# A change to a kernel

A Trainium2 kernel in raw Bass. Each change is traced through the code before it is run; then its result is given, and at the end why.

## The inputs

From the reference program:

~~~python
kernel_name = 'mk_gnn_ffn_d2_gnn_r16_11a3be'
~~~

The reference program's inputs, by name, type and shape:

~~~text
x: float32 [3125, 256]
src: int32 [53125]
dst: int32 [53125]
L0_gnn_Wq: float32 [256, 256]
L0_gnn_bq: float32 [256]
L0_gnn_Wk: float32 [256, 256]
L0_gnn_bk: float32 [256]
L0_gnn_Wv: float32 [256, 256]
L0_gnn_bv: float32 [256]
L0_gnn_Wp: float32 [256, 256]
L0_gnn_bp: float32 [256]
L0_gnn_ln_g: float32 [256]
L0_gnn_ln_b: float32 [256]
L0_gnn_W1: float32 [1024, 256]
L0_gnn_b1: float32 [1024]
L0_gnn_W2: float32 [256, 1024]
L0_gnn_b2: float32 [256]
L0_ffn_Wg: float32 [256, 8]
L0_ffn_bg: float32 [8]
L0_ffn_W1: float32 [8, 256, 1024]
L0_ffn_b1: float32 [8, 1024]
L0_ffn_W2: float32 [8, 1024, 256]
L0_ffn_b2: float32 [8, 256]
L1_gnn_W1: float32 [256, 512]
L1_gnn_a_src1: float32 [4, 128]
L1_gnn_a_dst1: float32 [4, 128]
L1_gnn_b1: float32 [512]
L1_gnn_W2: float32 [512, 512]
L1_gnn_a_src2: float32 [4, 128]
L1_gnn_a_dst2: float32 [4, 128]
L1_gnn_b2: float32 [512]
L1_gnn_W3: float32 [512, 256]
L1_gnn_a_src3: float32 [1, 256]
L1_gnn_a_dst3: float32 [1, 256]
L1_gnn_b3: float32 [256]
L1_gnn_M1: float32 [256, 256]
L1_gnn_mb1: float32 [256]
L1_gnn_M2: float32 [256, 128]
L1_gnn_mb2: float32 [128]
L1_gnn_M3: float32 [128, 256]
L1_gnn_mb3: float32 [256]
L1_ffn_Wr: float32 [256, 8]
L1_ffn_br: float32 [8]
L1_ffn_ln_g: float32 [8, 256]
L1_ffn_ln_b: float32 [8, 256]
L1_ffn_W1: float32 [8, 256, 1024]
L1_ffn_b1: float32 [8, 1024]
L1_ffn_W2: float32 [8, 1024, 256]
L1_ffn_b2: float32 [8, 256]
~~~

## The kernel

This version passes the check below. Parts that the changes do not touch are left out, as marked.

~~~python
from contextlib import ExitStack
import numpy as np
import concourse.bass as bass
from concourse import mybir
F32, BF16, I32, U32 = mybir.dt.float32, mybir.dt.bfloat16, mybir.dt.int32, mybir.dt.uint32
ALU = mybir.AluOpType
ACT = mybir.ActivationFunctionType
AX = mybir.AxisListType
P = 128
N, C, EDGES = 3125, 256, 53125
TILES = -(-N // P)
LAST = N - (TILES - 1) * P
PAIRS = -(-EDGES // (2 * P))
ITEMS = PAIRS + TILES - 1
SUBS = 2 * ITEMS
SUBP = -(-SUBS // P) * P
BLK = SUBP // P
GB = PAIRS // 2
NOWHERE = 4000
BIG = 1.0e30
# ... lines 21 to 27 stand in the diff
    def __init__(self, eng, sem):
        self.eng, self.sem, self.base, self.local, self.per, self.start, self.turns = eng, sem, 0, 0, None, 0, 0
    def loop(self, turns, per):
        self.start, self.per, self.turns = self.base + self.local, per, turns
        return self
    def at(self, t):
        self.base, self.local = self.start + t * self.per, 0
    def over(self):
        self.base, self.local = self.start + self.turns * self.per, 0
    def mark(self, ins):
        self.local += 1
        assert self.per is None or self.local <= self.per or isinstance(self.base, int), "chain"
        ins.then_inc(self.sem, 1)
    def wait(self):
        self.eng.wait_ge(self.sem, self.base + self.local)
    def __call__(self, ins):
        self.mark(ins)
        self.wait()
    def full(self):
        assert self.local == self.per, (self.local, self.per)
def apart(ph, eng):
    eng.sem_inc(ph.passes, 1)
def ready(t, slots=2):
    return t + slots + 1
def free(t):
    return t + 1
def sweep(eng, n, step):
    with eng.Fori(0, n // 2) as i:
        step(2 * i, 0)
# ... lines 57 to 63 stand in the diff
        for j in order:
# ... lines 65 to 70 stand in the diff
        turn(2 * i, 0, n)
        turn(2 * i, 1, n)
    done = (n - depth) // 2 * 2
    for r in range(n - done):
        turn(done, r, n - done)
def ringed(eng, n, ring, steps):
    assert n % ring == 0
    depth = len(steps) - 1
    steps = [s if s else (lambda t, r, i: None) for s in steps]
    def turn(base, i, r, limit):
        for j, step in enumerate(steps):
            d = r + depth - j
            if d >= 0 and d < limit:
                step(base + d, d % ring, i + d // ring)
# ... lines 85 to 91 left out
class Kit:
    def __init__(self, nc, ctx, ins, out):
        self.nc, self.ctx, self.ins, self.out = nc, ctx, ins, out
        sb, dram = self.sb, self.dram
        self.ps = [ctx.enter_context(nc.psum_tensor(f"ps{i}", [P, 512], F32)) for i in range(8)]
        self.ident = sb("ident", [P, P], F32)
        self.ones = sb("ones", [P, P], F32)
        self.before = sb("before", [P, P], F32)
# ... lines 100 to 103 left out
        self.acc = sb("acc", [P, TILES, ACCW], F32)
# ... lines 105 to 108 left out
        self.is_last = sb("is_last", [P, SUBP], F32)
        self.dst_rows = dram("dst_rows", [SUBP, P], BF16)
        self.src_rows = dram("src_rows", [SUBP, P], BF16)
        self.key_rows = dram("key_rows", [SUBP + 1, P], F32)
        self.off_rows = dram("off_rows", [SUBP, P], F32)
# ... lines 114 to 121 stand in the diff
        return self.nc.dram_tensor(name, shape, dt, kind="Internal").ap()
class Phase:
    def __init__(self, k, name):
        self.k, self.name, self.ctx, self.sems = k, name, ExitStack(), []
        self.passes = self.sem("passes")
# ... lines 127 to 132 left out
    def sem(self, name):
        self.sems.append(self.k.nc.alloc_semaphore(name=f"{self.name}_{name}"))
        return self.sems[-1]
    def sb(self, name, shape, dt=F32):
        return self.ctx.enter_context(self.k.nc.sbuf_tensor(f"{self.name}_{name}", shape, dt))
    def block(self):
        return self.ctx.enter_context(self.k.nc.Block())
def wide(row):
    return row.rearrange("(a c) -> a c", a=1).to_broadcast([P, row.shape[0]])
def phase_constants(k, rstd, shift):
    nc = k.nc
    with Phase(k, "const") as ph:
        cleared, base, link = ph.sem("cleared"), ph.sem("base"), ph.sem("link")
# ... lines 146 to 171 left out
        def _(sp):
# ... lines 173 to 177 left out
            sp.dma_start(k.x[0:LAST, TILES - 1, :], k.ins["x"][(TILES - 1) * P:N, :]).then_inc(loaded[-1], 16)
            sp.wait_ge(loaded[-1], 32)
def phase_items(k):
    nc = k.nc
    tail = EDGES - (PAIRS - 1) * 2 * P
    with Phase(k, "items") as ph:
# ... lines 184 to 187 left out
        turn = ph.sb("turn", [P, 1])
# ... lines 189 to 201 left out
        fed, made, link, stored, rows_out = ph.sem("fed"), ph.sem("made"), ph.sem("link"), ph.sem("stored"), ph.sem("rows_out")
# ... lines 203 to 213 left out
        def _(sp):
# ... lines 215 to 222 left out
            for tab, pad in ((k.dst_rows, padb), (k.src_rows, padb), (k.off_rows, padf)):
                sp.dma_start(tab[SUBS:SUBP, :], pad[0:SUBP - SUBS, :]).then_inc(stored, 16)
            sp.dma_start(k.key_rows[SUBS:SUBP + 1, :], padf[0:SUBP + 1 - SUBS, :]).then_inc(stored, 16)
            sp.wait_ge(rows_out, 2)
            for b, (k0, m) in enumerate(kb):
                for tab, tile in ((k.dst_rows, off_b), (k.src_rows, lo_b), (k.off_rows, offs), (k.key_rows, keys)):
                    sp.dma_start(tab[2 * k0:2 * (k0 + m), :].rearrange("(g s) e -> g (s e)", s=2), tile[0:m, b, :]).then_inc(stored, 16)
            sp.wait_ge(stored, 16 * 12)
        @block.tensor
        def _(pe):
            pe.wait_ge(fed, 1)
            for b in range(2):
                mm = nc.tensor.matmul(k.ps[0][0:TILES - 1, 0:1], passed[0:GB, b, :], k.ones[0:GB, 0:1],
                                      start=(b == 0), stop=(b == 1))
            mm.then_inc(made, 1)
            pe.wait_ge(fed, 2)
            nc.tensor.matmul(k.ps[1][:, 0:ITEMS], k.ones[0:TILES - 1, :], stepped[0:TILES - 1, :], start=True, stop=True)
            for b, (k0, m) in enumerate(kb):
                mm = nc.tensor.matmul(k.ps[2 + b][0:m, 0:1], stepped[0:TILES - 1, k0:k0 + m], k.ones[0:TILES - 1, 0:1],
# ... lines 242 to 244 left out
            for a, arr in enumerate((dst, src)):
                for s in range(2):
                    for b in range(2):
                        mm = nc.tensor.matmul(k.ps[4 + 2 * a + s][:, 0:ITEMS], arr[0:GB, b, s * P:(s + 1) * P],
# ... lines 249 to 251 left out
            for a, arr in enumerate((dst, src)):
                for q, (k0, m) in enumerate(kb):
                    for b in range(2):
                        mm = nc.tensor.matmul(k.ps[[0, 1][a]][0:m, q * 256:q * 256 + 256], sel[0:GB, b, k0:k0 + m],
# ... lines 256 to 310 left out
        self.k, self.src, self.eps, self.rstd, self.shift = k, src, eps, rstd, shift
        self.stats, self.mv, self.both = ph.sb("stats", [P, 5, 6]), ph.sb("mv", [P, 5, 2]), ph.sb("both", [P, TILES, 2])
        self.var_ready, self.root_ready = ph.sem("var_ready"), ph.sem("root_ready")
    def tiles(self, v, c, t0):
        for j in range(5):
            c.mark(v.bn_stats(self.stats[:, j:j + 1, :], self.src[:, t0 + j:t0 + j + 1, 0:C]))
        c.wait()
        for j in range(5):
            c.mark(v.bn_aggr(self.both[:, t0 + j, :], self.stats[:, j, :]))
        c.wait()
# ... lines 321 to 333 left out
        link = ph.sem("link")
# ... lines 335 to 356 left out
def phase_dense(k, name, kb, outs, stage, per_stage, evac, per_evac, loads=(), sb=(), stores=(), exps=None, evac_act=None, ahead=None):
    nc = k.nc
    with Phase(k, name) as ph:
        ph.buf = {n: ph.sb(n, shape, dt) for n, shape, dt in sb}
# ... lines 361 to 363 left out
        staged, turned, copied, made, taken, act_taken = (
            ph.sem(s) for s in ("staged", "turned", "copied", "made", "taken", "act_taken"))
        link_s, link_e, stored = ph.sem("link_s"), ph.sem("link_e"), ph.sem("stored")
        ph.capped, ph.exped, ph.summed, ph.divided = (ph.sem(s) for s in ("capped", "exped", "summed", "divided"))
        pst = [k.ps[0], k.ps[1]]
        pso = [[k.ps[2 + s * len(outs) + j] for j in range(len(outs))] for s in range(2)]
# ... lines 370 to 372 left out
        def _(sp):
# ... lines 374 to 382 left out
            if stores:
                sp.wait_ge(stored, 16 * len(stores))
        @block.vector
        def _(dve):
            dve.sem_inc(staged, 2)
            dve.sem_inc(taken, 2)
            cs = Chain(dve, link_s).loop(TILES, per_stage)
            ce = Chain(dve, link_e).loop(TILES, per_evac)
            if loads:
                dve.wait_ge(loaded, 16 * len(loads))
            def stage_step(t, slot):
                dve.wait_ge(turned, free(t))
                cs.at(t)
                stage(ph, t, slot, staged_tile[:, slot, :], cs).then_inc(staged, 1)
                cs.full()
            def evac_step(t, slot):
                dve.wait_ge(made, ready(t))
                ce.at(t)
                evac(ph, t, slot, pso[slot], ce).then_inc(taken, 1)
                ce.full()
            ph.dve = dve
            if ahead:
                first, second = (lambda t, slot, f=f: f(ph, t, slot) for f in ahead)
# ... lines 406 to 409 left out
        def _(act):
            act.sem_inc(copied, 2)
            def copy_step(t, slot):
                act.wait_ge(turned, ready(t))
                act.wait_ge(made, free(t))
                nc.scalar.copy(turned_tile[:, slot, :], pst[slot][:, 0:kb * P]).then_inc(copied, 1)
# ... lines 416 to 418 left out
            def evac_step(t, slot):
                act.wait_ge(made, ready(t))
                evac_act(t, pso[slot]).then_inc(act_taken, 1)
# ... lines 422 to 425 left out
        def _(pe):
            pe.sem_inc(turned, 2)
            pe.sem_inc(made, 2)
            if loads:
                pe.wait_ge(loaded, 16 * len(loads))
            def turn_step(t, slot):
                pe.wait_ge(staged, ready(t))
                pe.wait_ge(copied, free(t))
                for b in range(kb):
                    mm = nc.tensor.transpose(pst[slot][:, b * P:(b + 1) * P], staged_tile[:, slot, b * P:(b + 1) * P],
                                             k.ident[:])
                mm.then_inc(turned, 1)
            def product_step(t, slot):
                pe.wait_ge(copied, ready(t))
                pe.wait_ge(taken, free(t))
                if evac_act:
                    pe.wait_ge(act_taken, free(t))
                for j, (w, width) in enumerate(outs):
                    wt = ph.buf[w] if isinstance(w, str) else w
                    for b in range(kb):
                        mm = nc.tensor.matmul(pso[slot][j][:, 0:width], turned_tile[:, slot, b * P:(b + 1) * P],
                                              wt[:, b, 0:width], start=(b == 0), stop=(b == kb - 1))
                mm.then_inc(made, 1)
# ... lines 449 to 451 left out
def stage_normed(k, src, rstd, shift):
    def stage(ph, t, slot, dst, c):
# ... lines 454 to 456 left out
def row(buf, t, a, b):
    return buf[:, bass.ds(t, 1), a:b].rearrange("p a c -> p (a c)")
# ... lines 459 to 463 left out
def phase_qkv(k, rstd, shift):
# ... lines 465 to 469 left out
    phase_dense(
        k, "qkv", 2, [("wq", C), ("wkv", 2 * C)], stage_normed(k, k.x, rstd, shift), 0, evac, 1,
        sb=[("wq", [P, 2, C], F32), ("wkv", [P, 2, 2 * C], F32), ("bq", [P, C], F32), ("bkv", [P, 2 * C], F32)],
        loads=[("wq", weights(a["L0_gnn_Wq"])), ("wkv", weights(a["L0_gnn_Wkv"])),
               ("bq", wide(a["L0_gnn_bq"])), ("bkv", wide(a["L0_gnn_bkv"]))],
        stores=tile_stores(k.kv_table, k.acc, 2 * C))
def load_batches(sp, used, credits, tables, row_in, between=lambda: None):
# ... lines 477 to 483 left out
        for slot in range(2):
            sp.wait_ge(used, i * 8 + (4 * slot + 4 + credits))
            load(2 * i + (2 + slot), slot)
def phase_attention_edges(k):
    nc = k.nc
    RING = 8
    S = 4
    W = C + HEADS0
    with Phase(k, "edges0") as ph:
        rows = ph.sb("rows", [P, RING, 2, 2 * C])
        index = ph.sb("index", [P, RING, 2], I32)
        dst_row = ph.sb("dst_row", [P, 2, 4 * 256], BF16)
        minus_p, one_col, warm = ph.sb("minus_p", [P, 1]), ph.sb("one_col", [P, 1]), ph.sb("warm", [P, 1])
        hot_t = ph.sb("hot_t", [P, S, 256])
        hot = ph.sb("hot", [P, S, 2 * P])
        prod = ph.sb("prod", [P, 2, 2 * C])
# ... lines 500 to 506 stand in the diff
        row_in = [ph.sem(f"row_in{s}") for s in range(2)]
        hot_t_made, q_made, multiplied, reduced, clipped, exped, hot_made, weighted, summed, added = (
            ph.sem(s) for s in ("hot_t_made", "q_made", "multiplied", "reduced", "clipped", "exped", "hot_made",
                                "weighted", "summed", "added"))
        link_a, link_h = ph.sem("link_a"), ph.sem("link_h")
        psq, pso = k.ps[0:S], k.ps[S:2 * S]
        block = ph.block()
        @block.sync
        def _(sp):
            def clear_routed():
                sp.wait_ge(consts, 3)
                for j in range(ZERO_DMAS):
                    sp.dma_start(k.routed_in[j * P * per:(j + 1) * P * per, :].rearrange("(p r) c -> p (r c)", p=P),
                                 zero[:]).then_inc(zero_in, 16)
            load_batches(sp, hot_t_made, S, [(k.dst_rows, dst_row)], row_in, clear_routed)
            sp.wait_ge(zero_in, 16 * ZERO_DMAS)
        @block.gpsimd
        def _(pool):
            def gather(t, r, i):
# ... lines 526 to 531 left out
                if isinstance(t, int) and t == 1:
                    nc.gpsimd.memset(k.acc[:, :, 0:W], 0.0).then_inc(cleared, 1)
# ... lines 534 to 539 left out
        def _(act):
# ... lines 541 to 543 left out
            def one_hot_t(t, r, i):
                act.wait_ge(row_in[r // 4], (i + 1) * 16)
                act.wait_ge(q_made, free(t))
                act.activation(hot_t[:, r % S, :], dst_row[:, r // 4, r % 4 * 256:(r % 4 + 1) * 256], ACT.Abs,
                               bias=minus_p[:, 0:1]).then_inc(link_a, 1)
# ... lines 549 to 551 left out
            def exps(t, r, i):
                act.wait_ge(clipped, ready(t, S))
                act.wait_ge(summed, free(t))
                act.activation(out_rows[:, r % S, :, C:W], score[:, r % S, :].rearrange("p (s h) -> p s h", s=2),
                               ACT.Exp).then_inc(exped, 1)
            def one_hot(t, r, i):
                for s in range(2):
                    last = act.activation(hot[:, r % S, s * P:(s + 1) * P], k.iota_row[:, 0:P], ACT.Abs,
                                          bias=k.dst_in[:, bass.ds(2 * t + s, 1)], scale=-1.0)
                last.then_inc(link_h, 1)
# ... lines 562 to 571 left out
        def _(pe):
            pe.sem_inc(q_made, S)
            pe.sem_inc(summed, S)
            def q_of_edges(t, r, i):
                n = pe.value_load(k.item_tile[0:1, bass.ds(t, 1)], min_val=0, max_val=TILES - 1)
                pe.wait_ge(hot_t_made, ready(t, S))
                pe.wait_ge(multiplied, free(t))
                for s in range(2):
                    mm = nc.tensor.matmul(psq[r % S][:, s * C:(s + 1) * C], hot_t[:, r % S, s * P:(s + 1) * P],
                                          row(k.h, n, 0, C), start=True, stop=True)
                mm.then_inc(q_made, 1)
            def sums(t, r, i):
                pe.wait_ge(weighted, ready(t, S))
                pe.wait_ge(exped, ready(t, S))
                pe.wait_ge(hot_made, ready(t, S))
                pe.wait_ge(added, free(t))
                for s in range(2):
                    mm = nc.tensor.matmul(pso[r % S][:, 0:W], hot[:, r % S, s * P:(s + 1) * P], out_rows[:, r % S, s, :],
                                          start=(s == 0), stop=(s == 1))
                mm.then_inc(summed, 1)
            ringed(pe, ITEMS, RING, [q_of_edges, None, None, None, None, sums])
        @block.vector
        def _(dve):
# ... lines 595 to 597 left out
            v.tensor_scalar(minus_p[:], k.iota_p[:], -1.0, None, ALU.mult).then_inc(consts, 1)
            for s in (multiplied, reduced, clipped, weighted, added):
                dve.sem_inc(s, S)
            def stage_index(t, r):
                v.tensor_copy(index[:, r, :], k.src_of[:, bass.ds(2 * t, 2)]).then_inc(indexed, 1)
            def multiply(t, r, i):
                dve.wait_ge(gathered[r], (i + 1) * 32)
                dve.wait_ge(q_made, ready(t, S))
                dve.wait_ge(reduced, t + S - 1)
                v.tensor_tensor(prod[:, r % 2, :], psq[r % S][:, 0:2 * C], rows[:, r, :, 0:C], ALU.mult).then_inc(multiplied, 1)
            def reduce(t, r, i):
                dve.wait_ge(multiplied, ready(t, S))
                dve.wait_ge(exped, free(t))
                v.tensor_reduce(score[:, r % S, :], prod[:, r % 2, :].rearrange("p (g d) -> p g d", d=HD0), AX.X, ALU.add
                                ).then_inc(reduced, 1)
            def clip(t, r, i):
                dve.wait_ge(reduced, ready(t, S))
                v.tensor_scalar(score[:, r % S, :], score[:, r % S, :], 10.0, -10.0, ALU.min, ALU.max).then_inc(clipped, 1)
            def weigh(t, r, i):
                dve.wait_ge(summed, free(t))
                dve.wait_ge(exped, ready(t, S))
# ... lines 619 to 622 left out
            def add(t, r, i):
                n = dve.value_load(k.item_tile[0:1, bass.ds(t, 1)], min_val=0, max_val=TILES - 1)
                dve.wait_ge(weighted, ready(t, S))
                stage_index(t + RING, r)
                dve.wait_ge(summed, ready(t, S))
# ... lines 628 to 636 left out
def phase_attention_out(k, rstd, shift):
    nc, a = k.nc, k.ins
    def stage(ph, t, slot, dst, c):
# ... lines 640 to 642 left out
        return v.tensor_tensor(dst.rearrange("p (h d) -> p h d", d=HD0),
                               row(k.acc, t, 0, C).rearrange("p (h d) -> p h d", d=HD0),
                               den[:, slot, :].rearrange("p (h o) -> p h o", o=1).to_broadcast([P, HEADS0, HD0]), ALU.mult)
    def evac(ph, t, slot, ps, c):
        v, feat = nc.vector, ph.buf["feat"]
        c(v.tensor_scalar(feat[:, slot, :], row(k.x, t, 0, C), rstd[:, bass.ds(t, 1)], shift[:, bass.ds(t, 1)],
                          ALU.mult, ALU.add))
        c(v.tensor_tensor(feat[:, slot, :], feat[:, slot, :], ph.buf["bp"][:], ALU.add))
        return v.tensor_tensor(row(k.h, t, 0, C), ps[0][:, 0:C], feat[:, slot, :], ALU.add)
    phase_dense(k, "proj", 2, [("wp", C)], stage, 2, evac, 2,
                sb=[("wp", [P, 2, C], F32), ("bp", [P, C], F32), ("den", [P, 2, HEADS0], F32), ("feat", [P, 2, C], F32)],
                loads=[("wp", weights(a["L0_gnn_Wp"])), ("bp", wide(a["L0_gnn_bp"]))])
# ... lines 655 to 743 stand in the diff
                sp.dma_start(dst, src).then_inc(f.weights_in, 16)
# ... lines 745 to 775 stand in the diff
            return ctx.enter_context(k.nc.sbuf_tensor(f"{name}_{n}", shape, dt))
        self.logits = sb("logits", [P, TILES, EXPERTS], F32)
        self.share = sb("share", [P, TILES, 2], F32)
        self.place = sb("place", [P, TILES, 2], I32)
        self.expert = sb("expert", [P, 64], I32)
def phase_gate(k, name, r, wg, bg, rstd, shift):
    nc = k.nc
    def stage(ph, t, slot, dst, c):
        for d in (row(k.h, t, 0, C), dst):
            last = nc.vector.tensor_scalar(d, row(k.x, t, 0, C), rstd[:, bass.ds(t, 1)], shift[:, bass.ds(t, 1)],
                                           ALU.mult, ALU.add)
        return last
    def evac(ph, t, slot, ps, c):
        return nc.vector.tensor_tensor(row(r.logits, t, 0, EXPERTS), ps[0][:, 0:EXPERTS], ph.buf["bg"][:], ALU.add)
    phase_dense(k, name, 2, [("wg", EXPERTS)], stage, 0, evac, 0,
                sb=[("wg", [P, 2, EXPERTS], F32), ("bg", [P, EXPERTS], F32)],
                loads=[("wg", weights(wg)), ("bg", wide(bg))])
def phase_route(k, name, r):
    nc = k.nc
    TE = TILES * EXPERTS
    with Phase(k, name) as ph:
# ... lines 797 to 799 left out
        which = ph.sb("which", [P, TILES, 2])
        both, incl, pos, tmp = (ph.sb(n, [P, TILES, EXPERTS]) for n in ("both", "incl", "pos", "tmp"))
# ... lines 802 to 804 left out
        count, tiles_f, ends = (ph.sb(n, [P, EXPERTS]) for n in ("count", "tiles_f", "ends"))
        count_i = ph.sb("count_i", [P, EXPERTS], I32)
        placef = ph.sb("placef", [P, TILES, 2])
        of_tile = ph.sb("of_tile", [P, 2, 64])
        link, diff, exped, masked, counted, placed = (ph.sem(s) for s in ("link", "diff", "exped", "masked", "counted", "placed"))
# ... lines 810 to 822 left out
        def _(dve):
# ... lines 824 to 839 left out
            c(v.tensor_tensor(both[:], both[:], real[:].rearrange("p (t a) -> p t a", a=1).to_broadcast([P, TILES, EXPERTS]), ALU.mult))
# ... lines 841 to 845 left out
            v.tensor_tensor(r.share[:, :, 1], r1[:], e2[:], ALU.mult)
            dve.wait_ge(counted, 1)
            total = k.ps[1][:, 0:TE].rearrange("p (t e) -> p t e", e=EXPERTS)
            inner = k.ps[0][:, 0:TE].rearrange("p (t e) -> p t e", e=EXPERTS)
            dve.wait_ge(zeroed, 1)
            for e in range(EXPERTS):
                c.mark(v.tensor_tensor_scan(incl[:, :, e], total[:, :, e], zero[:, 0:TILES], 0.0, ALU.add, ALU.add))
# ... lines 853 to 865 stand in the diff
                c(v.tensor_reduce(placef[:, :, j], tmp[:], AX.X, ALU.add))
            c(v.tensor_copy(r.place[:], placef[:]))
            dve.sem_inc(placed, 1)
            c(v.tensor_scalar(of_tile[:, 0, :], k.iota_row[:, 0:64], ends[:, 0:1], None, ALU.is_ge))
            for e in range(1, EXPERTS - 1):
                c(v.scalar_tensor_tensor(of_tile[:, e % 2, :], k.iota_row[:, 0:64], ends[:, e:e + 1], of_tile[:, (e - 1) % 2, :],
                                         ALU.is_ge, ALU.add))
            v.tensor_copy(r.expert[:], of_tile[:, (EXPERTS - 2) % 2, :])
        @block.gpsimd
        def _(pool):
            pool.wait_ge(placed, 1)
            for t in range(TILES):
                m = P if t < TILES - 1 else LAST
                for j in range(2):
                    nc.gpsimd.indirect_dma_start(k.routed_in, bass.IndirectOffsetOnAxis(ap=r.place[0:m, t, j:j + 1], axis=0),
                                                 k.h[0:m, t, 0:C], None).then_inc(scattered, 16)
            pool.wait_ge(scattered, 16 * 2 * TILES)
# ... lines 883 to 944 stand in the diff
def phase_combine(k, name, r, rstd, shift, last):
    nc = k.nc
    RING = 8
    with Phase(k, name) as ph:
        got = ph.sb("got", [P, RING, C])
        gathered = [ph.sem(f"gathered{i}") for i in range(RING)]
        added, link, stored = ph.sem("added"), ph.sem("link"), ph.sem("stored")
        m = None if last else Moments(k, ph, k.x, 1e-5, rstd, shift)
        block = ph.block()
        steps = [(t, j) for t in range(TILES) for j in range(2)]
# ... lines 955 to 964 left out
        def _(dve):
            v, c = nc.vector, Chain(dve, link)
            for i, (t, j) in enumerate(steps):
# ... lines 968 to 971 left out
                v.scalar_tensor_tensor(k.x[0:m_, t, :], got[0:m_, i % RING, :], r.share[0:m_, t, j:j + 1], k.x[0:m_, t, :],
                                       ALU.mult, ALU.add).then_inc(added, 1)
# ... lines 974 to 983 left out
        def _(sp):
            if last:
                for g in range(TILES // 5):
                    n = 5 if g < TILES // 5 - 1 else 4
                    sp.wait_ge(added, 2 * (5 * g + n))
                    sp.dma_start(k.out[5 * g * P:(5 * g + n) * P, :].rearrange("(t p) c -> p t c", p=P),
                                 k.x[:, 5 * g:5 * g + n, :]).then_inc(stored, 16)
                sp.wait_ge(added, 2 * TILES)
                sp.dma_start(k.out[(TILES - 1) * P:N, :], k.x[0:LAST, TILES - 1, :]).then_inc(stored, 16)
                sp.wait_ge(stored, 16 * (TILES // 5 + 1))
# ... lines 994 to 1002 left out
        def sb(n, shape):
            return ctx.enter_context(k.nc.sbuf_tensor(f"span_{n}", shape, BF16))
# ... lines 1005 to 1007 left out
        self.tail = sb("tail", [P, BLK, P])
        self.in_item = sb("in_item", [P, BLK, P])
        self.carry = sb("carry", [4, SUBP + 1])
        self.down = sb("down", [4, SUBP])
        self.up = sb("up", [4, SUBP])
def phase_spans(k, s, layers):
    nc = k.nc
    flat, at, parts = k.h[:].rearrange("p t c -> p (t c)"), 0, []
    def take(*shape):
# ... lines 1017 to 1023 left out
    with Phase(k, "spans") as ph:
        key, off = ph.sb("key", [P, BLK, P]), ph.sb("off", [P, BLK, P])
        first_next = ph.sb("first_next", [P, BLK])
        first, last_ = ph.sb("first", [4, SUBP + 1]), ph.sb("last", [4, SUBP + 1])
        same, low = ph.sb("same", [P, BLK, P]), ph.sb("low", [P, BLK, P])
        loaded, link, flagged, turned = ph.sem("loaded"), ph.sem("link"), ph.sem("flagged"), ph.sem("turned")
# ... lines 1030 to 1032 left out
        def _(sp):
# ... lines 1034 to 1041 left out
            for w, vecs, _, wt, av in parts:
                sp.dma_start(wt, weights(w)).then_inc(w_loaded, 16)
                for i, vec in enumerate(vecs):
                    sp.dma_start(av[:, i, :], wide(vec.rearrange("h d -> (h d)"))).then_inc(w_loaded, 16)
# ... lines 1046 to 1048 left out
        def _(dve):
# ... lines 1050 to 1083 left out
            for w, (vec, _), wa, wt, av in parts:
                heads, width = vec.shape
# ... lines 1086 to 1104 left out
        self.rows = buf["shared"][:, 0:ring * 2 * self.W].rearrange("p (r s w) -> p r s w", s=2, w=self.W)
# ... lines 1106 to 1113 left out
def phase_gat_dense(k, g, kb, w, wa, ahead, stage, sb, loads):
    nc = k.nc
    H, D = g.H, g.D
# ... lines 1117 to 1129 left out
def phase_gat_scores(k, g):
    nc, H = k.nc, g.H
    RING = 8
    HT = H * TILES
    with Phase(k, f"gat{g.n}_scores") as ph:
        rows = ph.sb("rows", [P, 2, 2, 4 * 256], BF16)
# ... lines 1136 to 1142 left out
        hots, chosen, made, masked, picks, dst_taken, cut, link = (
            ph.sem(s) for s in ("hots", "chosen", "made", "masked", "picks", "dst_taken", "cut", "link"))
# ... lines 1145 to 1231 left out
        turned, masked, scanned, ends_in, carried, cins, passed, back_out, taken, shifted, exped, link = (
            ph.sem(n) for n in ("turned", "masked", "scanned", "ends_in", "carried", "cins", "passed", "back_out", "taken",
                                "shifted", "exped", "link"))
# ... lines 1235 to 1316 left out
def phase_gat_edges(k, g):
    nc, H, D = k.nc, g.H, g.D
    S = 4
    RING = 2 * S if H == 1 else S
# ... lines 1321 to 1323 left out
    B = g.W - A + H + 1
    with Phase(k, f"gat{g.n}_edges") as ph:
        rows = [g.rows[:, r] for r in range(RING)]
# ... lines 1327 to 1346 left out
            def scale(t, r, i):
                slot = r % S
                act.wait_ge(bare, ready(t, S))
                act.wait_ge(summed, free(t))
                for s in range(2):
                    for h in range(H - by_act, H):
                        last = act.mul(hot[:, slot, s, h, :], hot[:, slot, s, H, :],
                                       g.of_src[:, h, bass.ds(2 * t + s, 1)])
                last.then_inc(scaled, 1)
# ... lines 1356 to 1416 left out
        link, shifted, exped = ph.sem("link"), ph.sem("shifted"), ph.sem("exped")
# ... lines 1418 to 1444 left out
        v, part = nc.vector, ph.buf["part"]
# ... lines 1446 to 1461 left out
            last = v.scalar_tensor_tensor(ph.buf["part"][:, slot, h * D:(h + 1) * D], row(k.h, t, a, b), g.own[:, h, bass.ds(t, 1)],
                                          row(k.acc, t, a, b), ALU.mult, ALU.add)
        last.then_inc(ph.summed, 1)
    def divide(ph, t, slot):
        part = ph.buf["part"][:, slot, :]
# ... lines 1467 to 1478 left out
        return v.tensor_tensor(dst, ph.buf["part"][:, slot, :], ph.buf["neg"][:, slot, :], ALU.add)
# ... lines 1480 to 1508 left out
    heads, width = a["L1_gnn_a_src1"].shape
# ... lines 1510 to 1518 left out
        ahead, stage, sb, loads, kb = None, stage_normed(k, k.x, rstd, shift), [], [], C // P
# ... lines 1520 to 1531 left out
    rstd, shift = k.sb("rstd", [P, TILES], F32), k.sb("shift", [P, TILES], F32)
# ... lines 1533 to 1571 left out
~~~

## The check

Each version is built for the chip and then run in the instruction-level simulator with its race detector on. The run must end, and the outputs must be finite and agree with the reference within bounds. A version can fail by a data race, a semaphore race, a deadlock, NaN or inf, wrong values, a read of memory that it has not written, or a refusal by the build. The simulator fills memory that was never written with NaN and refuses most reads of bytes that still belong to an earlier tile. The race detector takes semaphore waits and drains, with what follows from them, as order. Queue order serves between TensorE's matmuls and transposes, except in the row-tile case below; on another engine it does not order a compute instruction's write after an earlier compute instruction's read, whatever the distance. It also counts as data races, when nothing orders them, two engines on one PSUM bank and 32-partition quadrant, reads included; two matmuls from different row tiles of one tiling mode into one bank and quadrant; and two Pool instructions in which different Q7 cores both read or both write the same 16 partitions, the cores being counted from each operand's start partition. A wait on an engine's compute instruction covers its earlier compute instructions. Most reads of SBUF or PSUM bytes last written under another tensor's name are refused, padding included.

## Change 1, to the kernel above

~~~diff
--- before.py
+++ after.py
@@ -21,7 +21,8 @@
 HEADS0, HD0 = 8, 32
 HID = 1024
 EXPERTS = 8
-SLOTS_X = (2 * N + EXPERTS * (P - 1)) // P
+GROUP = 2 * P
+SLOTS_X = (2 * N + EXPERTS * (GROUP - 1)) // GROUP
 TABW = 516
 ACCW = 524
 class Chain:
@@ -57,7 +58,7 @@
         step(2 * i + 1, 1)
     if n % 2:
         step(n - 1, 0)
-def staggered(eng, n, steps, order=None):
+def staggered(eng, n, steps, order=None, unrolled=False):
     depth = len(steps) - 1
     order = [j for j in order or range(len(steps)) if steps[j]]
     def turn(base, r, limit):
@@ -65,6 +66,10 @@
             d = r + depth - j
             if 0 <= d < limit:
                 steps[j](base + d, d % 2)
+    if unrolled:
+        for r in range(-depth, n):
+            turn(0, r, n)
+        return
     for r in range(-depth, 0):
         turn(0, r, n)
     with eng.Fori(0, (n - depth) // 2) as i:
@@ -114,8 +119,8 @@
         self.kv_table = dram("kv_table", [TILES * P, 512], F32)
         self.h_table = dram("h_table", [TILES * P, TABW], F32)
         self.h_table3 = dram("h_table3", [TILES * P, 257], F32)
-        self.routed_in = dram("routed_in", [SLOTS_X * P, C], F32)
-        self.routed_out = dram("routed_out", [SLOTS_X * P, C], F32)
+        self.routed_in = dram("routed_in", [SLOTS_X * GROUP, C], F32)
+        self.routed_out = dram("routed_out", [SLOTS_X * GROUP, C], F32)
     def sb(self, name, shape, dt):
         return self.ctx.enter_context(self.nc.sbuf_tensor(name, shape, dt))
     def dram(self, name, shape, dt):
@@ -500,7 +505,7 @@
         score = ph.sb("score", [P, S, 2 * HEADS0])
         out_rows = ph.sb("out_rows", [P, S, 2, W])
         per = 2
-        ZERO_DMAS = SLOTS_X // per
+        ZERO_DMAS = SLOTS_X * GROUP // (P * per)
         zero, zero_in = ph.sb("zero", [P, per * C]), ph.sem("zero_in")
         cleared, consts, indexed = ph.sem("cleared"), ph.sem("consts"), ph.sem("indexed")
         gathered = [ph.sem(f"gathered{r}") for r in range(RING)]
@@ -655,89 +660,106 @@
 class Ffn:
     def __init__(self, ph, sets):
         self.w1, self.w2 = ph.sb("w1", [P, sets, 2, HID]), ph.sb("w2", [P, sets, HID // P, C])
-        self.b1, self.b2 = ph.sb("b1", [P, sets, HID // P]), ph.sb("b2", [P, sets, C])
-        self.g, self.b = ph.sb("g", [P, sets, 2]), ph.sb("b", [P, sets, 2])
-        self.rows, self.turned = ph.sb("rows", [P, 2, C]), ph.sb("turned", [P, 2, 2, P])
-        self.hidden = ph.sb("hidden", [P, 2, HID // P, P])
+        self.b1 = ph.sb("b1", [P, EXPERTS, HID // P])
+        self.rows, self.turned = ph.sb("rows", [P, 2, 2, C]), ph.sb("turned", [P, 2, 2, GROUP])
+        self.hidden = ph.k.acc[:].rearrange("p t w -> p (t w)")[:, 0:2 * HID // P * GROUP].rearrange("p (s j n) -> p s j n", s=2, j=HID // P)
         self.rows_ready, self.turns, self.copies = ph.sem("rows_ready"), ph.sem("turns"), ph.sem("copies")
         self.ups, self.gelus, self.downs, self.taken = (ph.sem(s) for s in ("ups", "gelus", "downs", "taken"))
         self.rows_in, self.up_in, self.down_in = ([ph.sem(f"{n}{s}") for s in range(2)] for n in ("rows_in", "up_in", "down_in"))
         self.warm = ph.sb("warm", [P, 1])
-        self.weights_in = ph.sem("weights_in")
-def ffn_tensor(k, f, pe, n, wait_rows, wait_up, wait_down, multi):
+        self.weights_in, self.biases_turned = ph.sem("weights_in"), ph.sem("biases_turned")
+BANKS = HID // P // 2
+def ffn_tensor(k, f, pe, n, wait_rows, wait_up, wait_down, multi, first, tail=GROUP):
     nc = k.nc
-    pst, psh = [k.ps[0], k.ps[1]], [[k.ps[2], k.ps[3]], [k.ps[4], k.ps[5]]]
-    pso = [k.ps[6], k.ps[7]]
-    for s in (f.turns, f.ups, f.downs):
-        pe.sem_inc(s, 2)
+    pst, psh, pso = [k.ps[0], k.ps[1]], k.ps[2:2 + BANKS], [k.ps[6], k.ps[7]]
+    pe.sem_inc(f.turns, 2)
+    pe.sem_inc(f.downs, 2)
+    pe.sem_inc(f.ups, BANKS)
+    first()
+    def width(t):
+        return tail if isinstance(t, int) and t == n - 1 else GROUP
     def turn(t, slot):
         wait_rows(pe, t, slot)
         pe.wait_ge(f.copies, free(t))
-        for b in range(2):
-            mm = nc.tensor.transpose(pst[slot][:, b * P:(b + 1) * P], f.rows[:, slot, b:C:2], k.ident[:])
+        for s in range(width(t) // P):
+            for b in range(2):
+                mm = nc.tensor.transpose(pst[slot][:, b * GROUP + s * P:b * GROUP + (s + 1) * P],
+                                         f.rows[:, slot, s, b:C:2], k.ident[:])
         mm.then_inc(f.turns, 1)
     def up(t, slot):
+        m = width(t)
         wait_up(pe, t, slot)
         pe.wait_ge(f.copies, ready(t))
-        pe.wait_ge(f.gelus, free(t))
         w = slot if multi else 0
-        for j in range(HID // P):
-            for b in range(2):
-                mm = nc.tensor.matmul(psh[slot][j // 4][:, (j % 4) * P:(j % 4 + 1) * P], f.w1[:, w, b, j:HID:HID // P],
-                                      f.turned[:, slot, b, :], start=(b == 0), stop=(b == 1))
-        mm.then_inc(f.ups, 1)
+        for q in range(BANKS):
+            pe.wait_ge(f.gelus, t * BANKS + q + 1)
+            for j in (2 * q, 2 * q + 1):
+                for b in range(2):
+                    mm = nc.tensor.matmul(psh[q][:, j % 2 * GROUP:j % 2 * GROUP + m], f.w1[:, w, b, j * P:(j + 1) * P],
+                                          f.turned[:, slot, b, 0:m], start=(b == 0), stop=(b == 1))
+            mm.then_inc(f.ups, 1)
     def down(t, slot):
         wait_down(pe, t, slot)
-        pe.wait_ge(f.gelus, ready(t))
+        pe.wait_ge(f.gelus, (t + 2) * BANKS)
         pe.wait_ge(f.taken, free(t))
         w = slot if multi else 0
-        for j in range(HID // P):
-            mm = nc.tensor.matmul(pso[slot][:, 0:C], f.hidden[:, slot, j, :], f.w2[:, w, j, :],
-                                  start=(j == 0), stop=(j == HID // P - 1))
+        for s in range(width(t) // P):
+            for j in range(HID // P):
+                mm = nc.tensor.matmul(pso[slot][:, s * C:(s + 1) * C], f.hidden[:, slot, j, s * P:(s + 1) * P],
+                                      f.w2[:, w, j, :], start=(j == 0), stop=(j == HID // P - 1))
         mm.then_inc(f.downs, 1)
-    staggered(pe, n, [turn, up, down])
-def turned_copy(k, f, dve, wait_up, multi, affine):
+    staggered(pe, n, [turn, up, down], unrolled=not multi)
+def turned_copy(k, f, dve, n, of, tail=GROUP):
     v = k.nc.vector
     dve.sem_inc(f.copies, 2)
     def copy(t, slot):
-        w = slot if multi else 0
-        wait_up(dve, t, slot)
+        m = tail if isinstance(t, int) and t == n - 1 else GROUP
         dve.wait_ge(f.turns, ready(t))
-        dve.wait_ge(f.ups, free(t))
+        dve.wait_ge(f.ups, t * BANKS)
         ps = k.ps[slot]
-        if affine:
+        if of:
+            scale, offset = of(t)
             for b in range(2):
-                last = v.tensor_scalar(f.turned[:, slot, b, :], ps[:, b * P:(b + 1) * P], f.g[:, w, b:b + 1],
-                                       f.b[:, w, b:b + 1], ALU.mult, ALU.add)
+                last = v.tensor_scalar(f.turned[:, slot, b, 0:m], ps[:, b * GROUP:b * GROUP + m], scale(b), offset(b),
+                                       ALU.mult, ALU.add)
         else:
-            last = v.tensor_copy(f.turned[:, slot, :, :], ps[:, 0:2 * P].rearrange("p (b n) -> p b n", b=2))
+            last = v.tensor_copy(f.turned[:, slot, :, 0:m], ps[:, 0:2 * GROUP].rearrange("p (b n) -> p b n", b=2)[:, :, 0:m])
         last.then_inc(f.copies, 1)
     return copy
-def ffn_scalar(k, f, act, n, wait_up, multi):
-    act.sem_inc(f.gelus, 2)
+def ffn_scalar(k, f, act, n, expert, tail=GROUP, unrolled=False):
+    act.sem_inc(f.gelus, BANKS)
     def gelu(t, slot):
-        w = slot if multi else 0
-        wait_up(act, t, slot)
-        act.wait_ge(f.ups, ready(t))
+        m = tail if isinstance(t, int) and t == n - 1 else GROUP
+        e = expert(t)
         act.wait_ge(f.downs, free(t))
-        for j in range(HID // P):
-            last = act.activation(f.hidden[:, slot, j, :], k.ps[2 + 2 * slot + j // 4][:, (j % 4) * P:(j % 4 + 1) * P],
-                                  ACT.Gelu, bias=f.b1[:, w, j:j + 1])
-        last.then_inc(f.gelus, 1)
+        for q in range(BANKS):
+            act.wait_ge(f.ups, (t + 1) * BANKS + q + 1)
+            for j in (2 * q, 2 * q + 1):
+                last = act.activation(f.hidden[:, slot, j, 0:m], k.ps[2 + q][:, j % 2 * GROUP:j % 2 * GROUP + m],
+                                      ACT.Gelu, bias=e(j))
+            last.then_inc(f.gelus, 1)
     act.activation(f.warm[:], k.ones[:, 0:1], ACT.Gelu)
-    sweep(act, n, gelu)
+    if unrolled:
+        for t in range(n):
+            gelu(t, t % 2)
+    else:
+        sweep(act, n, gelu)
 def phase_node_ffn(k, rstd, shift):
     nc, a = k.nc, k.ins
+    groups, tail = -(-TILES // 2), P if TILES % 2 else GROUP
     with Phase(k, "ffn0") as ph:
         f = Ffn(ph, 1)
-        part = ph.sb("part", [P, 2, C])
+        part = ph.sb("part", [P, 2, 2, C])
+        ln_g, ln_b, b2 = ph.sb("g", [P, 2]), ph.sb("b", [P, 2]), ph.sb("b2", [P, C])
+        b1_rows = ph.sb("b1_rows", [HID // P, P])
         link = ph.sem("link")
         block = ph.block()
-        loads = [(f.w1[:, 0], a["L0_gnn_W1"].rearrange("(p b) n -> p b n", b=2)),
-                 (f.w2[:, 0], a["L0_gnn_W2"].rearrange("(p j) n -> p j n", p=P)),
-                 (f.b1[:, 0, :], a["L0_gnn_b1"].rearrange("(p j) -> p j", p=P)), (f.b2[:, 0, :], wide(a["L0_gnn_b2"])),
-                 (f.g[:, 0, :], a["L0_gnn_ln_g"].rearrange("(p b) -> p b", b=2)),
-                 (f.b[:, 0, :], a["L0_gnn_ln_b"].rearrange("(p b) -> p b", b=2))]
+        loads = [(b1_rows[:], a["L0_gnn_b1"].rearrange("(j q) -> j q", q=P)),
+                 (f.w1[:, 0], a["L0_gnn_W1"].rearrange("(p b) n -> p b n", b=2)),
+                 (f.w2[:, 0], a["L0_gnn_W2"].rearrange("(j q) n -> q j n", q=P)),
+                 (b2[:], wide(a["L0_gnn_b2"])),
+                 (ln_g[:], a["L0_gnn_ln_g"].rearrange("(p b) -> p b", b=2)),
+                 (ln_b[:], a["L0_gnn_ln_b"].rearrange("(p b) -> p b", b=2))]
         @block.sync
         def _(sp):
             for dst, src in loads:
@@ -745,31 +767,45 @@
             sp.wait_ge(f.weights_in, 16 * len(loads))
         @block.tensor
         def _(pe):
-            pe.wait_ge(f.weights_in, 16 * len(loads))
-            ffn_tensor(k, f, pe, TILES, lambda e, t, s: e.wait_ge(f.rows_ready, ready(t)),
-                       lambda e, t, s: None, lambda e, t, s: None, False)
+            def turn_biases():
+                pe.wait_ge(f.weights_in, 16 * len(loads))
+                nc.tensor.transpose(k.ps[7][:, 0:HID // P], b1_rows[:], k.ident[0:HID // P, 0:HID // P]).then_inc(f.biases_turned, 1)
+                pe.wait_ge(f.biases_turned, 2)
+            ffn_tensor(k, f, pe, groups, lambda e, t, s: e.wait_ge(f.rows_ready, ready(t)),
+                       lambda e, t, s: None, lambda e, t, s: None, False, turn_biases, tail)
         @block.scalar
         def _(act):
-            act.wait_ge(f.weights_in, 16 * len(loads))
-            ffn_scalar(k, f, act, TILES, lambda e, t, s: None, False)
+            act.wait_ge(f.biases_turned, 1)
+            act.copy(f.b1[:, 0, :], k.ps[7][:, 0:HID // P]).then_inc(f.biases_turned, 1)
+            act.wait_ge(f.biases_turned, 2)
+            ffn_scalar(k, f, act, groups, lambda t: lambda j: f.b1[:, 0, j:j + 1], tail, True)
         @block.vector
         def _(dve):
             v = nc.vector
             dve.sem_inc(f.rows_ready, 2)
             dve.sem_inc(f.taken, 2)
             dve.wait_ge(f.weights_in, 16 * len(loads))
-            c = Chain(dve, link).loop(TILES, 2)
+            c = Chain(dve, link).loop(groups, 2)
+            def tiles(t):
+                return tail // P if isinstance(t, int) and t == groups - 1 else 2
             def stage(t, slot):
                 dve.wait_ge(f.turns, free(t))
-                v.tensor_scalar(f.rows[:, slot, :], row(k.h, t, 0, C), rstd[:, bass.ds(t, 1)], shift[:, bass.ds(t, 1)],
-                                ALU.mult, ALU.add).then_inc(f.rows_ready, 1)
+                for s in range(tiles(t)):
+                    last = v.tensor_scalar(f.rows[:, slot, s, :], row(k.h, 2 * t + s, 0, C), rstd[:, bass.ds(2 * t + s, 1)],
+                                           shift[:, bass.ds(2 * t + s, 1)], ALU.mult, ALU.add)
+                last.then_inc(f.rows_ready, 1)
             def take(t, slot):
+                n = tiles(t)
                 c.at(t)
-                c(v.tensor_tensor(part[:, slot, :], row(k.h, t, 0, C), f.b2[:, 0, :], ALU.add))
+                c(v.tensor_tensor(part[:, slot, 0:n, :], k.h[:, bass.ds(2 * t, n), 0:C],
+                                  b2[:].rearrange("p (a c) -> p a c", a=1).to_broadcast([P, n, C]), ALU.add))
                 dve.wait_ge(f.downs, ready(t))
-                c(v.tensor_tensor(part[:, slot, :], part[:, slot, :], k.ps[6 + slot][:, 0:C], ALU.add))
-                v.tensor_tensor(row(k.x, t, 0, C), row(k.x, t, 0, C), part[:, slot, :], ALU.add).then_inc(f.taken, 1)
-            staggered(dve, TILES, [stage, turned_copy(k, f, dve, lambda e, t, s: None, False, True), None, take])
+                c(v.tensor_tensor(part[:, slot, 0:n, :], part[:, slot, 0:n, :],
+                                  k.ps[6 + slot][:, 0:n * C].rearrange("p (a c) -> p a c", c=C), ALU.add))
+                v.tensor_tensor(k.x[:, bass.ds(2 * t, n), :], k.x[:, bass.ds(2 * t, n), :], part[:, slot, 0:n, :], ALU.add
+                                ).then_inc(f.taken, 1)
+            of = lambda t: (lambda b: ln_g[:, b:b + 1], lambda b: ln_b[:, b:b + 1])
+            staggered(dve, groups, [stage, turned_copy(k, f, dve, groups, of, tail), None, take], unrolled=True)
 class Route:
     def __init__(self, k, ctx, name):
         def sb(n, shape, dt):
@@ -853,13 +889,13 @@
             c.wait()
             c(v.tensor_tensor(pos[:], incl[:], total, ALU.subtract))
             c(v.tensor_tensor(pos[:], pos[:], inner, ALU.add))
-            c(v.tensor_scalar(count[:], incl[:, TILES - 1, :], float(P - 1), None, ALU.add))
+            c(v.tensor_scalar(count[:], incl[:, TILES - 1, :], float(GROUP - 1), None, ALU.add))
             c(v.tensor_copy(count_i[:], count[:]))
-            c(v.tensor_scalar(count_i[:], count_i[:], 7, None, ALU.arith_shift_right))
+            c(v.tensor_scalar(count_i[:], count_i[:], 8, None, ALU.arith_shift_right))
             c(v.tensor_copy(tiles_f[:], count_i[:]))
             c(v.tensor_tensor_scan(ends[:], tiles_f[:], zero[:, 0:EXPERTS], 0.0, ALU.add, ALU.add))
             c(v.tensor_tensor(count[:], ends[:], tiles_f[:], ALU.subtract))
-            c(v.tensor_scalar(count[:], count[:], float(P), None, ALU.mult))
+            c(v.tensor_scalar(count[:], count[:], float(GROUP), None, ALU.mult))
             c(v.tensor_tensor(pos[:], pos[:], count[:].rearrange("p (a e) -> p a e", a=1).to_broadcast([P, TILES, EXPERTS]), ALU.add))
             for j in range(2):
                 c(v.tensor_tensor(tmp[:], pos[:], hot[:, j], ALU.mult))
@@ -883,62 +919,83 @@
 def phase_experts(k, name, r, prefix, norm):
     nc, a = k.nc, k.ins
     w = {n: a[f"{prefix}_{n}"] for n in ("W1", "b1", "W2", "b2")}
-    if norm:
-        w |= {n: a[f"{prefix}_{n}"] for n in ("ln_g", "ln_b")}
     with Phase(k, name) as ph:
         f = Ffn(ph, 2)
-        result = ph.sb("result", [P, 2, C])
-        stored, drained = ph.sem("stored"), ph.sem("drained")
+        result = ph.sb("result", [P, 2, 2, C])
+        b1_rows = ph.sb("b1_rows", [EXPERTS * HID // P, P])
+        b2 = ph.sb("b2", [P, EXPERTS, C])
+        scale, offset = ph.sb("scale", [P, EXPERTS, 2]), ph.sb("offset", [P, EXPERTS, 2])
+        stored, drained, shared_in = ph.sem("stored"), ph.sem("drained"), ph.sem("shared_in")
         block = ph.block()
-        up_dmas = 4 if norm else 2
+        shared = 3 if norm else 1
         def rows_there(e, t, slot):
             e.wait_ge(f.rows_in[slot], (t // 2 + 1) * 16)
         def up_there(e, t, slot):
-            e.wait_ge(f.up_in[slot], (t // 2 + 1) * (16 * up_dmas))
+            e.wait_ge(f.up_in[slot], (t // 2 + 1) * 16)
         def down_there(e, t, slot):
-            e.wait_ge(f.down_in[slot], (t // 2 + 1) * 32)
+            e.wait_ge(f.down_in[slot], (t // 2 + 1) * 16)
+        def expert(eng, t):
+            return eng.value_load(r.expert[0:1, bass.ds(t, 1)], min_val=0, max_val=EXPERTS - 1)
         @block.sync
         def _(sp):
-            def expert(t):
-                return sp.value_load(r.expert[0:1, bass.ds(t, 1)], min_val=0, max_val=EXPERTS - 1)
+            sp.dma_start(b1_rows[:], w["b1"].rearrange("e (j q) -> (e j) q", q=P)).then_inc(f.weights_in, 16)
+            if norm:
+                for tile, n_ in ((scale, "ln_g"), (offset, "ln_b")):
+                    sp.dma_start(tile[:], a[f"{prefix}_{n_}"].rearrange("e (p b) -> p e b", b=2)).then_inc(shared_in, 16)
             def load_rows(t, slot):
                 sp.wait_ge(f.turns, free(t))
-                sp.dma_start(f.rows[:, slot, :], k.routed_in[bass.ds(t * P, P), :]).then_inc(f.rows_in[slot], 16)
+                sp.dma_start(f.rows[:, slot], k.routed_in[bass.ds(t * GROUP, GROUP), :].rearrange("(s p) c -> p s c", p=P)
+                             ).then_inc(f.rows_in[slot], 16)
+                if isinstance(t, int) and t == 1:
+                    sp.dma_start(b2[:], w["b2"].rearrange("(a e) c -> a e c", a=1).to_broadcast([P, EXPERTS, C])).then_inc(shared_in, 16)
             def load_up(t, slot):
-                n, s = expert(t), f.up_in[slot]
-                sp.wait_ge(f.gelus, free(t))
-                sp.dma_start(f.w1[:, slot], w["W1"][bass.ds(n, 1)].rearrange("a (p b) n -> p (a b) n", b=2)).then_inc(s, 16)
-                sp.dma_start(f.b1[:, slot, :], w["b1"][bass.ds(n, 1)].rearrange("a (p j) -> p (a j)", p=P)).then_inc(s, 16)
-                if norm:
-                    for tile, n_ in ((f.g, "ln_g"), (f.b, "ln_b")):
-                        sp.dma_start(tile[:, slot, :], w[n_][bass.ds(n, 1)].rearrange("a (p b) -> p (a b)", b=2)).then_inc(s, 16)
+                n = expert(sp, t)
+                sp.wait_ge(f.ups, t * BANKS)
+                sp.dma_start(f.w1[:, slot], w["W1"][bass.ds(n, 1)].rearrange("a (p b) n -> p (a b) n", b=2)).then_inc(f.up_in[slot], 16)
             def load_down(t, slot):
-                n, s = expert(t), f.down_in[slot]
-                sp.wait_ge(f.taken, free(t))
-                sp.dma_start(f.w2[:, slot], w["W2"][bass.ds(n, 1)].rearrange("a (p j) n -> p (a j) n", p=P)).then_inc(s, 16)
-                sp.dma_start(f.b2[:, slot, :], w["b2"][bass.ds(n, 1)].to_broadcast([P, C])).then_inc(s, 16)
+                n = expert(sp, t)
+                sp.wait_ge(f.downs, free(t))
+                sp.dma_start(f.w2[:, slot], w["W2"][bass.ds(n, 1)].rearrange("a (j q) n -> q (a j) n", q=P)).then_inc(f.down_in[slot], 16)
             staggered(sp, SLOTS_X, [load_rows, load_up, load_down])
         @block.tensor
         def _(pe):
-            ffn_tensor(k, f, pe, SLOTS_X, rows_there, up_there, down_there, True)
+            def turn_biases():
+                pe.wait_ge(f.weights_in, 16)
+                nc.tensor.transpose(k.ps[7][:, 0:EXPERTS * HID // P], b1_rows[:],
+                                    k.ident[0:EXPERTS * HID // P, 0:EXPERTS * HID // P]).then_inc(f.biases_turned, 1)
+                pe.wait_ge(f.biases_turned, 2)
+            ffn_tensor(k, f, pe, SLOTS_X, rows_there, up_there, down_there, True, turn_biases)
         @block.scalar
         def _(act):
-            ffn_scalar(k, f, act, SLOTS_X, up_there, True)
+            act.wait_ge(f.biases_turned, 1)
+            act.copy(f.b1[:].rearrange("p e j -> p (e j)"), k.ps[7][:, 0:EXPERTS * HID // P]).then_inc(f.biases_turned, 1)
+            act.wait_ge(f.biases_turned, 2)
+            def bias(t):
+                n = expert(act, t)
+                return lambda j: f.b1[:, bass.ds(n, 1), j:j + 1].rearrange("p e j -> p (e j)")
+            ffn_scalar(k, f, act, SLOTS_X, bias)
         @block.vector
         def _(dve):
             dve.sem_inc(f.taken, 2)
+            dve.wait_ge(shared_in, 16 * shared)
+            def affine(t):
+                n = expert(dve, t)
+                return (lambda b: scale[:, bass.ds(n, 1), b:b + 1].rearrange("p e b -> p (e b)"),
+                        lambda b: offset[:, bass.ds(n, 1), b:b + 1].rearrange("p e b -> p (e b)"))
             def take(t, slot):
-                down_there(dve, t, slot)
+                n = expert(dve, t)
                 dve.wait_ge(f.downs, ready(t))
                 dve.wait_ge(drained, free(t))
-                nc.vector.tensor_tensor(result[:, slot, :], k.ps[6 + slot][:, 0:C], f.b2[:, slot, :], ALU.add).then_inc(f.taken, 1)
-            staggered(dve, SLOTS_X, [turned_copy(k, f, dve, up_there, True, norm), None, take])
+                nc.vector.tensor_tensor(result[:, slot], k.ps[6 + slot][:, 0:2 * C].rearrange("p (s c) -> p s c", c=C),
+                                        b2[:, bass.ds(n, 1), :].to_broadcast([P, 2, C]), ALU.add).then_inc(f.taken, 1)
+            staggered(dve, SLOTS_X, [turned_copy(k, f, dve, SLOTS_X, affine if norm else None), None, take])
         @block.gpsimd
         def _(pool):
             pool.sem_inc(drained, 2)
             def store(t, slot):
                 pool.wait_ge(f.taken, ready(t))
-                pool.dma_start(k.routed_out[bass.ds(t * P, P), :], result[:, slot, :]).then_inc(stored, 16)
+                pool.dma_start(k.routed_out[bass.ds(t * GROUP, GROUP), :].rearrange("(s p) c -> p s c", p=P), result[:, slot]
+                               ).then_inc(stored, 16)
                 pool.wait_ge(stored, (t + 1) * 16)
                 pool.sem_inc(drained, 1)
             sweep(pool, SLOTS_X, store)
~~~

### Trace

1. Inventory, in diff order.
   - `GROUP = 256`; `SLOTS_X` changes.
   - `staggered` gains `unrolled`.
   - `routed_in` and `routed_out` are sized by `GROUP`; `ZERO_DMAS` changes.
   - `Ffn`: `b1` holds all experts, `rows`/`turned` double, `hidden` becomes a view of `k.acc`, and `b2`, `g`, `b` leave.
   - `ffn_tensor`: `pst` on ps0-1, `psh` on ps2-5 one step deep, `pso` on ps6-7; `ups` and `gelus` count per bank.
   - `turned_copy`, `ffn_scalar`: new waits and operand callbacks.
   - `phase_node_ffn`: 13 groups, biases turned through ps7.
   - `phase_route`: constants 255, shift 8, 256.
   - `phase_experts`: one-time `b1`, `b2`, `ln_g`, `ln_b`; new `shared_in`.

2. Do the slots cover every routing? `SLOTS_X` = (6250 + 8·255)//256 = 8290//256 = 32, the largest possible sum of ceil(c/256). DRAM tables hold 8192 rows. `ZERO_DMAS` = 32·256/(128·2) = 32, each clearing 256 rows, so all 8192 are zeroed. Routing computes (c+255)>>8 and bases of (ends − tiles)·256, consistent with 256-row slots. `r.expert` has 64 entries and counts seven ends, so values stay in 0..7, also for unused slots.

3. Does `hidden` fit in `acc`? `2 * HID // P * GROUP` is 16·256 = 4096 floats; `acc` has 25·524 = 13100. It is a view of the same tensor, so the name does not change. Printed users of `acc` before it are qkv, edges0 and proj (`row(k.acc, t, 0, C)`), whose values go on into `k.h`. Later GAT users of `acc` are partly omitted; old attention sums stood there before the change as well, so a user expecting zeros would already need its own clearing. Each gelu writes `hidden[..., 0:m]` before `down` reads it.

4. PSUM layout. ps0/ps1: 2·256 columns, a full 2 KiB bank. ps2..5: two j of 256 each. ps6/7: 2·256. Does the second group's `start` in a bank harm the first? In `up`, j=2q runs b=0,1 to the end before j=2q+1 starts; in `down`, s=0 runs its eight matmuls before s=1. The Trainium skill's PSUM page says `first_mm` clears bits and leaves data, and the finished group adds nothing more. That closes it.

5. Semaphores of the MLP core. `ups` and `gelus` start at 4.
   - `up(t)` bank q waits `gelus >= 4t+q+1`. Gelu (t−1,q) brings it to 4+4(t−1)+q+1, the same number. At t=0 values 1..4 are met at once.
   - Gelu (t,q) waits `ups >= 4(t+1)+q+1`; `up(t)` bank q gives 4+4t+q+1.
   - `down(t)` waits `gelus >= 4(t+2)`: 4+4(t+1).
   - Gelu waits `downs >= t+1`: `down(t−2)` gives 2+(t−1), which frees the hidden slot.
   - Copy waits `ups >= 4t`: `up(t−2)` gives 4+4(t−1) = 4t, which frees `turned`.
   Thus no bank among 2..5 is written by PE while ACT reads it, and the increment sits on the last matmul of both j.

6. Deadlock in ffn0? PE order: turn0; turn1, up0; turn2, up1, down0. DVE order: stage0; stage1, copy0; stage2, copy1; stage3, copy2, take0. Stage2 needs `turns>=3`, turn0. Copy2 needs `turns>=5` (turn2, which follows up0, which needs copy0) and `ups>=8` (up0). Up1 needs copy1 and gelu0 per bank; take0 needs down0, after gelu0. Everything advances. The middle trip repeats this shape.

7. Tail: 25 tiles, 13 groups, tail 128. Group 12: `tiles` gives 1, `width` 128, copy takes `b*256 : b*256+128`, where turn s=0 wrote. Gelu and `down` use the first 128 columns; `take` uses n=1, tile 24. No unwritten column is read.

8. ffn0 DVE ordering. `part[slot]` is rewritten two takes later: the third instruction of take(t−2), which reads it, precedes the first instruction of take(t−1), whose Chain wait covers it. `loop(groups, 2)` matches two Chain calls; at group 12 the base is 24. `rows` is guarded by `turns >= t+1`, the last turn to read that slot.

9. Bias turning. `b1_rows` [8,128] against an 8×8 identity gives [128,8] in ps7; experts use 64 rows and a 64×64 identity, giving 64 columns, viewed as (e j). Is ps7 overwritten by slot-1 `down` too soon? PE waits `biases_turned, 2`, reached only after ACT's copy, which itself waits 1. This also separates the narrow-K transpose from later matmuls. ACT waits 2 before using `f.b1`, so its own write has landed. fp32 transposes write fp32, which is legal.

10. Index agreement. Output partition m of `up` for j is hidden unit j·128+m; bias row is (j q), and W2 is `(j q) n -> q j n`. Columns `b:C:2` match W1's `(p b)` and the `ln_g` layout. Values agree.

11. Experts, removed waits. `up_there` left DVE and ACT because scale, offset and b1 are no longer reloaded; `down_there` left `take` because `b2` is permanent. Who loads them first? DVE waits `shared_in >= 48` (norm) or 16. Is the `b2` DMA reached before SP depends on DVE? SP runs `load_rows(0)`, then `load_rows(1, 1)` as integers in the prologue, waiting only `turns >= 2`, given by `pe.sem_inc(f.turns, 2)` before `first()`. The DMA is issued; it occurs once, since the epilogue begins at 30. No cycle.

12. Experts reuse. `load_up(t)` waits `ups >= 4t`, so `up(t−2)` released w1; `load_down(t)` waits `downs >= t+1`, so `down(t−2)` released w2. Each in-flight slot has its own semaphore with one DMA, and the reader has consumed the previous count. At t=31: `up_in[1]` reaches 16·16 = 256, as (31//2+1)·16 asks. SP up(3) needs up1, which needs only loads already issued. `result` is guarded by `drained >= t+1`; the store waits `taken >= t+3`.

13. Legality. Dynamic `bass.ds(n,1)` [P,1] scalars and biases resemble forms already used with `rstd` and `k.dst_in`. `value_load` on ACT is the form least shown in the printed lines. DVE broadcast of `b2` is a step-0 read with one PSUM input, allowed by the PSUM page. Weight rearrangement `(a j)` merges with a=1.

14. Space. Experts gain: rows +2, turned +2, result +2, b2 +6, b1_rows +0.5, hidden −8 KiB, about +4.5 KiB. The phase comes to roughly 53 KiB, under the roughly 59 KiB that edges0 already takes. The full total cannot be formed.

15. Weighing. No count, bank or slot fails. The riskiest new access is ps7 and the single-buffered ps2-5 banks, closed by `pe.wait_ge(f.biases_turned, 2)` and `pe.wait_ge(f.gelus, t * BANKS + q + 1)`. The residual risk is build space and unseen users of `acc`. A pass is expected.

Verdict before the run: it passes the check (chance of passing: 84 in 100).

### Result

The version passed the check. It also gave the right result on a Trainium2 chip.

## Why change 1 passed

A near version failed with a semaphore race:

~~~text
SemaphoreRace: PE (I-2765) increments semaphore 104:ffn0_ups from 7 to 8 and is not ordered after DVE (I-3506)'s wait for it >= 4, which can be met by Activation (I-3314) (incremented it to 4) and also by this update: on hardware the wait may pass after either.
~~~

From that version to this one (the hunks that bear on the fault; 5 others are left out):

~~~diff
--- before.py
+++ after.py
@@ -670,9 +670,11 @@
         self.weights_in, self.biases_turned = ph.sem("weights_in"), ph.sem("biases_turned")
 BANKS = HID // P // 2
-def ffn_tensor(k, f, pe, n, wait_rows, wait_up, wait_down, multi, tail=GROUP):
+def ffn_tensor(k, f, pe, n, wait_rows, wait_up, wait_down, multi, first, tail=GROUP):
     nc = k.nc
     pst, psh, pso = [k.ps[0], k.ps[1]], k.ps[2:2 + BANKS], [k.ps[6], k.ps[7]]
     pe.sem_inc(f.turns, 2)
     pe.sem_inc(f.downs, 2)
+    pe.sem_inc(f.ups, BANKS)
+    first()
     def width(t):
         return tail if isinstance(t, int) and t == n - 1 else GROUP
@@ -727,5 +729,4 @@
 def ffn_scalar(k, f, act, n, expert, tail=GROUP, unrolled=False):
     act.sem_inc(f.gelus, BANKS)
-    act.sem_inc(f.ups, BANKS)
     def gelu(t, slot):
         m = tail if isinstance(t, int) and t == n - 1 else GROUP
~~~

The near version broke at `f.ups`, which needs a seed and is counted by PE. In this version both come from PE: `pe.sem_inc(f.ups, BANKS)` stands before `first()`, and all later increments are the `mm.then_inc(f.ups, 1)` of `up`. One engine's queue thus makes the count 4, then 5 to 8 for group 0.

In the near version Activation seeded it with `act.sem_inc(f.ups, BANKS)` in `ffn_scalar`, while PE counted. DVE's blamed wait is very likely copy(1): `dve.wait_ge(f.ups, t * BANKS)`, that is >= 4. The message names the two increments that could meet it: Activation's to 4, and PE's 7 to 8, which is the last bank of up(0). The `gelus` waits of up(0), for 1 to 4, are all met by Activation's `gelus` seed, which precedes the `ups` seed; so no printed line puts PE's four increments after the `ups` seed.

The rule comes from the check and the message: a wait must not be reachable by differing, unordered increments. What the near version would do on a chip was not run. The remaining counts hold too: up(t) bank q needs `gelus` 4t+q+1, which gelu(t−1, q) reaches exactly.

The trace in hindsight. The forecast was right. Step 5 decided it: its thresholds recount correctly, such as 4+4(t−1) = 4t for `ups` after up(t−2). The gap is that step 5 says "`ups` and `gelus` start at 4" without asking which engine seeds each, and that is the one difference the near version failed on; step 11 looked at the seeder, but only of `turns`. Step 3 rested on left-out users of `acc`, and step 14 could not form the space total; the result settles both for the simulator and for this chip run, along with step 13's doubt about `value_load` on ACT.

To carry over. When a change gives a counting semaphore a starting credit, check which engine adds the credit as well as the numbers: if another engine does the counting and nothing orders the two, an early wait can be met by either.
